# A change to a kernel

A Trainium2 kernel in Tile for eight cores. Each change is traced through the code before it is run; then its result is given, and at the end why.

## The inputs

From the reference program:

~~~python
kernel_name = 'mk_adaln_d1_jaxref_r4_7e2388'
~~~

The reference program's inputs, by name, type and shape, before any split over the cores:

~~~text
L0_attn_query: bfloat16 [4, 2048, 256]
L0_attn_Wq: bfloat16 [256, 256]
L0_attn_Wk: bfloat16 [256, 256]
L0_attn_Wv: bfloat16 [256, 256]
L0_attn_Wo: bfloat16 [256, 256]
L0_attn_lambda_q1: bfloat16 [8]
L0_attn_lambda_k1: bfloat16 [8]
L0_attn_lambda_q2: bfloat16 [8]
L0_attn_lambda_k2: bfloat16 [8]
L0_attn_subln_w: bfloat16 [16]
L0_ffn_weight: bfloat16 [256, 256]
L0_c: bfloat16 [4, 256]
L0_wmod: bfloat16 [256, 1536]
~~~

## The kernel

This version passes the check below.

~~~python
import contextlib
from collections import deque
import numpy as np
import concourse.bass as bass
from concourse import mybir
from concourse.libnrt import PhysicalAddress, get_dma_mask_from_physical, logical_to_physical_core_id
from concourse.masks import make_identity
F32 = mybir.dt.float32
BF16 = mybir.dt.bfloat16
I16 = mybir.dt.int16
I32 = mybir.dt.int32
AF = mybir.ActivationFunctionType
ALU = mybir.AluOpType
AX = mybir.AxisListType
LAMBDA_INIT = float(0.8 - 0.6 * np.exp(-0.3 * 12))
EPS = 1e-5
QSCALE = float(8 ** -0.5 * 128.0 * np.log2(np.e))
EXP_SCALE = float(np.log(2.0) / 128.0)
C0 = 2.015625
THETA = float(np.log2(0.33180817732757184))
T_BIAS = float(127 * 128 + 128.0 * THETA)
SUM_LO, SUM_HI = float(2.0 ** -60), float(2.0 ** 100)
def input_shard_spec():
    return {
        "L0_attn_query": (("core_a", "core_b"), None, None),
        "L0_c": (("core_a", "core_b"), None),
    }
def kernel(tc, ins, outs):
    nc = tc.nc
    out = outs[0]
    xq = ins["L0_attn_query"]
    pid = nc.partition_id()
    half = pid % 2
    with (
        tc.tile_pool(name="const", bufs=1) as cp,
        tc.tile_pool(name="work", bufs=2) as wp,
        tc.tile_pool(name="epool", bufs=8) as ep,
        tc.tile_pool(name="dpool", bufs=4) as dp,
        contextlib.ExitStack() as stack,
    ):
        PSUM = bass.MemoryType.PSUM
        nc.scalar.preload_act_table_set("natural_log_exp_and_others")
        x_t = [cp.tile([128, 8, 256], BF16, name=f"x{hx}") for hx in range(2)]
        wmod = cp.tile([128, 2, 1536], BF16, name="wmod")
        wmod_v = ins["L0_wmod"][:, :].rearrange("(o p) f -> p o f", p=128)
        cT = cp.tile([128, 2], BF16, name="cT")
        lamv = cp.tile([128, 4, 8], BF16, name="lamv")
        subrow = cp.tile([128, 16], BF16, name="subrow")
        def load_x(hx, j):
            src_off = half * 1024 if hx == 0 else (1 - half) * 1024
            xv = xq[0, bass.ds(src_off, 1024), :].rearrange("(p t) e -> p t e", p=128)
            nc.sync.dma_start(out=x_t[hx][:, 4 * j:4 * j + 4, :], in_=xv[:, 4 * j:4 * j + 4, :])
        def load_w(name, eng):
            t = cp.tile([128, 2, 256], BF16, name="n_" + name)
            eng.dma_start(out=t[:], in_=ins[name][:, :].rearrange("(o p) e -> p o e", p=128))
            return t
        nc.scalar.dma_start(out=cT[:], in_=ins["L0_c"][0, :].rearrange("(o p) -> p o", p=128),
                            allow_slow_non_contiguous=True)
        load_x(0, 0)
        wk_n = load_w("L0_attn_Wk", nc.sync)
        nc.sync.dma_start(out=wmod[:, :, 0:512], in_=wmod_v[:, :, 0:512])
        wq_n = load_w("L0_attn_Wq", nc.sync)
        wv_n = load_w("L0_attn_Wv", nc.sync)
        load_x(0, 1)
        load_x(1, 0)
        load_x(1, 1)
        for j, nm in enumerate(("q1", "k1", "q2", "k2")):
            nc.sync.dma_start(out=lamv[:, j, :],
                              in_=ins["L0_attn_lambda_" + nm][:].partition_broadcast(128))
        nc.sync.dma_start(out=subrow[:], in_=ins["L0_attn_subln_w"][:].partition_broadcast(128))
        nc.sync.dma_start(out=wmod[:, :, 512:1536], in_=wmod_v[:, :, 512:1536])
        wo_n = load_w("L0_attn_Wo", nc.sync)
        wf_n = load_w("L0_ffn_weight", nc.sync)
        ident = cp.tile([128, 128], BF16, name="ident")
        epsb = cp.tile([128, 1], F32, name="epsb")
        nc.gpsimd.memset(epsb[:], EPS)
        make_identity(nc, ident[:])
        mask4 = cp.tile([128, 4], F32, name="mask4")
        v_t = [cp.tile([128, 4, 16, 32], BF16, name=f"v{sc}") for sc in range(4)]
        v0_t = [cp.tile([128, 4, 16, 32], BF16, name=f"w{sc}") for sc in range(4)]
        ones = cp.tile([128, 128], F32, name="ones")
        onesb = cp.tile([128, 128], BF16, name="onesb")
        def v_pads(sc):
            for vt, one in ((v_t[sc], 1.0), (v0_t[sc], C0)):
                nc.gpsimd.memset(vt[:].bitcast(F32)[:, :, :, 8:16], 0.0)
                nc.gpsimd.memset(vt[:, :, :, 16:17], one)
        mod = cp.tile([128, 12], F32, name="mod")
        opc = cp.tile([128, 4], F32, name="opc")
        silu = cp.tile([128, 2], BF16, name="silu")
        kT = [cp.tile([128, 2, 512], BF16, name=f"kT{sc}") for sc in range(4)]
        qm = [cp.tile([128, 2, 4, 512], BF16, name=f"qm{t}") for t in range(2)]
        xTs = [cp.tile([128, 2, 512], BF16, name=f"xT{sc}") for sc in range(4)]
        qts = {}
        lnb = {}
        ps = {}
        def bank(name, tag="d", dt=F32):
            return ps["a"].tile([128, 512 if dt == F32 else 1024], dt, name=name, tag=tag)
        def rstd_of(dst, src, scale):
            nc.scalar.activation(dst, src, AF.Ln, bias=epsb[:, 0:1], scale=scale)
            nc.scalar.activation(dst, dst, AF.Exp, scale=-0.5)
        def mod_part(j0, j1, pmod):
            for j in range(j0, j1):
                for o in range(2):
                    nc.tensor.matmul(pmod[:, j:j + 1], lhsT=wmod[:, o, 128 * j:128 * j + 128],
                                     rhs=silu[:, o:o + 1], start=(o == 0), stop=(o == 1))
            nc.vector.tensor_copy(mod[:, j0:j1], pmod[:, j0:j1])
        def transpose_w(src, pt):
            for o in range(2):
                for e in range(2):
                    nc.tensor.transpose(pt[:, 256 * e + 128 * o:256 * e + 128 * o + 128],
                                        src[:, o, 128 * e:128 * e + 128], ident[:])
        def bn(sc, ts):
            if sc not in lnb:
                lnb[sc] = wp.tile([128, 4, 2], F32, name="mv")
            sts = [wp.tile([128, 6], F32, name="st", bufs=4) for t in ts]
            for t, st in zip(ts, sts):
                nc.vector.bn_stats(out=st[:], in_=x_t[sc // 2][:, (sc % 2) * 4 + t, :])
            for t, st in zip(ts, sts):
                nc.vector.bn_aggr(out=lnb[sc][:, t, :], in_=st[:])
        def ln_rstd(sc):
            mv = lnb[sc]
            rs = wp.tile([128, 4], F32, name="rs")
            rstd_of(rs[:], mv[:, :, 1], 1.0)
            lnb[sc] = (mv, rs)
        def ln_nmr(sc):
            mv, rs = lnb.pop(sc)
            nmr = wp.tile([128, 4], F32, name="nmr")
            nc.vector.scalar_tensor_tensor(out=nmr[:], in0=mv[:, :, 0], scalar=-1.0, in1=rs[:],
                                           op0=ALU.mult, op1=ALU.mult)
            return rs, nmr
        def ln_norm(sc, engs):
            rs, nmr = ln_nmr(sc)
            xh = wp.tile([128, 4, 256], BF16, name="xh")
            for t in range(4):
                engs[t].tensor_scalar(out=xh[:, t, :], in0=x_t[sc // 2][:, (sc % 2) * 4 + t, :],
                                      scalar1=rs[:, t:t + 1], scalar2=nmr[:, t:t + 1],
                                      op0=ALU.mult, op1=ALU.add)
            lnb[sc] = xh
        def x_tr(sc, px0, px1):
            xh = lnb.pop(sc)
            for e, px in ((0, px0), (1, px1)):
                for t in range(4):
                    nc.tensor.transpose(px[:, 128 * t:128 * t + 128], xh[:, t, 128 * e:128 * e + 128], ident[:])
        def x_affine(dst, px, e, k, on_act):
            if on_act:
                nc.scalar.activation(dst, px, AF.Identity, bias=mod[:, 3 * k + e:3 * k + e + 1],
                                     scale=opc[:, k + e:k + e + 1])
            else:
                nc.vector.tensor_scalar(out=dst, in0=px, scalar1=opc[:, k + e:k + e + 1],
                                        scalar2=mod[:, 3 * k + e:3 * k + e + 1], op0=ALU.mult, op1=ALU.add)
        def proj(dst, w, sc, f):
            for e in range(2):
                nc.tensor.matmul(dst, lhsT=w[:, 256 * e + 128 * f:256 * e + 128 * f + 128], rhs=xTs[sc][:, e, :],
                                 start=(e == 0), stop=(e == 1))
        def v_mm(pv, sc, tp):
            for t in range(2):
                for e in range(2):
                    nc.tensor.matmul(pv[:, 256 * t:256 * t + 256],
                                     lhsT=xTs[sc][:, e, 128 * (2 * tp + t):128 * (2 * tp + t) + 128],
                                     rhs=wvT[:, 256 * e:256 * e + 256], start=(e == 0), stop=(e == 1))
            return v_t[sc][:, 2 * tp:2 * tp + 2, :, 0:16], pv[:].rearrange("p (t h d) -> p t h d", t=2, d=16)
        def v0_of(sc):
            nc.gpsimd.tensor_scalar(out=v0_t[sc][:, :, :, 0:16], in0=v_t[sc][:, :, :, 0:16],
                                    scalar1=C0, scalar2=0.0, op0=ALU.mult, op1=ALU.add)
        def mask_q(eng, tch, c, i):
            eng.tensor_scalar(out=qm[tch][:, c, i, :], in0=qts[(tch, c)][:], scalar1=mask4[:, i:i + 1],
                              scalar2=0.0, op0=ALU.mult, op1=ALU.add)
        cf = cp.tile([128, 2], F32, name="cf")
        sg = cp.tile([128, 2], F32, name="sg")
        wkT = cp.tile([128, 512], BF16, name="wkT")
        wqT = cp.tile([128, 512], BF16, name="wqT")
        wvT = cp.tile([128, 512], BF16, name="wvT")
        pool_ops, vec_ops = nc.gpsimd, nc.vector
        ET = mybir.EngineType
        def manual():
            m = tc.manual_schedule(engines={ET.PE, ET.Activation, ET.DVE, ET.Pool})
            m.__enter__()
            return m
        order = [manual()]
        with tc.tile_pool(name="ps_p", bufs=1, space=PSUM) as pp:
            def pbank(name, dt=BF16):
                return pp.tile([128, 1024 if dt == BF16 else 512], dt, name=name)
            ptk, ptq, ptv = pbank("ptk"), pbank("ptq"), pbank("ptv")
            pmod = pbank("pmod0", F32)
            px0, px1 = pbank("px0"), pbank("px1")
            pk, pq = pbank("pk0", F32), pbank("pq0", F32)
            junk = cp.tile([128, 256], F32, name="junk")
            nc.vector.memset(junk[:], 0.0)
            def warm(n):
                for _ in range(n):
                    nc.tensor.matmul(pq[:], lhsT=junk[:, 0:64].bitcast(BF16), rhs=junk[:].bitcast(BF16),
                                     start=True, stop=True)
            warm(9)
            nc.vector.tensor_copy(cf[:], cT[:])
            nc.scalar.activation(sg[:], cf[:], AF.Exp, scale=-1.0)
            nc.vector.tensor_scalar(out=sg[:], in0=sg[:], scalar1=1.0, scalar2=3.0e38, op0=ALU.add, op1=ALU.min)
            nc.vector.reciprocal(out=sg[:], in_=sg[:])
            nc.vector.tensor_mul(silu[:], sg[:], cf[:])
            nc.vector.tensor_reduce(
                out=mask4[:], in_=ident[:].rearrange("p (r i d) -> p i r d", r=4, i=4),
                op=ALU.add, axis=AX.XY)
            nc.vector.tensor_scalar_mul(mask4[:], mask4[:], QSCALE)
            transpose_w(wk_n, ptk)
            nc.scalar.copy(wkT[:], ptk[:, 0:512])
            mod_part(0, 4, pmod)
            warm(6)
            bn(0, range(4))
            transpose_w(wq_n, ptq)
            ln_rstd(0)
            warm(4)
            ln_norm(0, (vec_ops, vec_ops, pool_ops, vec_ops))
            nc.vector.tensor_scalar_add(opc[:, 0:2], mod[:, 2:4], 1.0)
            nc.scalar.copy(wqT[:], ptq[:, 0:512])
            x_tr(0, px0, px1)
            x_affine(xTs[0][:, 0, :], px0[:, 0:512], 0, 0, False)
            x_affine(xTs[0][:, 1, :], px1[:, 0:512], 1, 0, True)
            proj(pk[:], wkT, 0, 0)
            proj(pq[:], wqT, 0, 0)
            nc.scalar.copy(kT[0][:, 0, :], pk[:])
            nc.vector.tensor_scalar_mul(qm[0][:, 0, 0, :], pq[:], mask4[:, 0:1])
            transpose_w(wv_n, ptv)
            nc.scalar.copy(wvT[:], ptv[:, 0:512])
            qts[(0, 0)] = wp.tile([128, 512], BF16, name="qt", bufs=4)
            nc.vector.tensor_copy(qts[(0, 0)][:], pq[:])
            v_pads(0)
            bn(1, range(4))
            every = cp.tile([128, 8, 1024], BF16, name="every")
        ps["a"] = stack.enter_context(tc.tile_pool(name="ps_a", bufs=1, space=PSUM, reuse_waits="tile"))
        ps_s = tc.tile_pool(name="ps_s", bufs=2, space=PSUM, reuse_waits="tile")
        ps["s"] = ps_s.__enter__()
        def prep_items(sc):
            def tr():
                px = bank("px", "d", BF16)
                x_tr(sc, px[:, 0:512], px[:, 512:1024])
                for e in range(2):
                    x_affine(xTs[sc][:, e, :], px[:, 512 * e:512 * e + 512], e, 0, False)
            def k0():
                pk = bank("pk")
                proj(pk[:], wkT, sc, 0)
                nc.vector.tensor_copy(kT[sc][:, 0, :], pk[:])
            return [tr, k0] + v_items(sc)
        def v_items(sc):
            def vv(tp):
                pv = bank("pv")
                nc.vector.tensor_copy(*v_mm(pv, sc, tp))
                if tp == 1:
                    v0_of(sc)
            return [lambda: vv(0), lambda: vv(1)]
        def k1(sc):
            pk = bank("pk")
            proj(pk[:], wkT, sc, 1)
            nc.vector.tensor_copy(kT[sc][:, 1, :], pk[:])
        def q_item(tch, c):
            pq = bank("pq")
            proj(pq[:], wqT, tch, c)
            qts[(tch, c)] = wp.tile([128, 512], BF16, name="qt", bufs=4)
            nc.vector.tensor_copy(qts[(tch, c)][:], pq[:])
        gate = cp.tile([128, 4], F32, name="gate")
        g_abs = cp.tile([128, 4], F32, name="g_abs")
        nlam = cp.tile([128, 1], F32, name="nlam")
        woT = cp.tile([128, 2, 256], BF16, name="woT")
        wfT = cp.tile([128, 2, 256], BF16, name="wfT")
        wo_s = cp.tile([128, 2, 256], BF16, name="wo_s")
        subs = cp.tile([128, 1], F32, name="subs")
        wabs = cp.tile([128, 2, 256], F32, name="wabs")
        wsum = cp.tile([128, 1], F32, name="wsum")
        wsc = cp.tile([128, 1], F32, name="wsc")
        hsc = cp.tile([128, 2], F32, name="hsc")
        gsc = cp.tile([128, 2], F32, name="gsc")
        tpos = cp.tile([128, 2, 256], BF16, name="tpos")
        tneg = cp.tile([128, 2, 256], BF16, name="tneg")
        def w_lam():
            lp = cp.tile([128, 2, 8], F32, name="lp")
            ls = cp.tile([128, 2], F32, name="ls")
            nc.vector.tensor_mul(lp[:, 0, :], lamv[:, 0, :], lamv[:, 1, :])
            nc.vector.tensor_mul(lp[:, 1, :], lamv[:, 2, :], lamv[:, 3, :])
            nc.vector.tensor_reduce(out=ls[:], in_=lp[:], op=ALU.add, axis=AX.X)
            nc.scalar.activation(ls[:], ls[:], AF.Exp)
            nc.vector.tensor_sub(nlam[:], ls[:, 1:2], ls[:, 0:1])
            nc.vector.tensor_scalar_add(nlam[:], nlam[:], -LAMBDA_INIT)
        def w_mod():
            mod_part(4, 12, bank("pmod"))
            nc.vector.tensor_scalar_add(opc[:, 2:4], mod[:, 8:10], 1.0)
        def w_gate():
            for k, j in ((0, 4), (2, 10)):
                g, ab = gate[:, k:k + 2], g_abs[:, k:k + 2]
                nc.vector.scalar_tensor_tensor(out=ab, in0=mod[:, j:j + 2], scalar=-1.0, in1=mod[:, j:j + 2],
                                               op0=ALU.mult, op1=ALU.max)
                nc.vector.tensor_scalar(out=g, in0=mod[:, j:j + 2], scalar1=0.0, scalar2=2.0,
                                        op0=ALU.is_ge, op1=ALU.mult)
            nc.vector.tensor_scalar_max(g_abs[:], g_abs[:], 0.25)
            nc.vector.scalar_tensor_tensor(out=gate[:], in0=gate[:], scalar=-1.0, in1=g_abs[:],
                                           op0=ALU.add, op1=ALU.mult)
        def w_sub():
            sel = cp.tile([128, 16], F32, name="sel")
            nc.vector.tensor_reduce(out=sel[:], in_=ident[:].rearrange("p (j d) -> p d j", d=16),
                                    op=ALU.add, axis=AX.X)
            nc.vector.tensor_mul(sel[:], sel[:], subrow[:])
            nc.vector.tensor_reduce(out=subs[:], in_=sel[:], op=ALU.add, axis=AX.X)
            nc.vector.tensor_scalar_mul(subs[:], subs[:], 1.0 - LAMBDA_INIT)
        def w_o1():
            for o in range(2):
                nc.vector.tensor_scalar_mul(wo_s[:, o, :], wo_n[:, o, :], gate[:, o:o + 1])
        def w_o2():
            pt = bank("pt", "d", BF16)
            transpose_w(wo_s, pt)
            nc.vector.tensor_scalar_mul(woT[:].rearrange("p e f -> p (e f)"), pt[:, 0:512], subs[:, 0:1])
        def w_f1():
            nc.vector.scalar_tensor_tensor(out=wabs[:], in0=wf_n[:], scalar=-1.0, in1=wf_n[:],
                                           op0=ALU.mult, op1=ALU.max)
        def w_f2():
            nc.vector.tensor_reduce(out=wsum[:], in_=wabs[:], op=ALU.add, axis=AX.XY)
        def w_f3():
            pws = bank("pws")
            nc.tensor.matmul(pws[:, 0:1], lhsT=ones[:], rhs=wsum[:], start=True, stop=True)
            nc.vector.tensor_scalar(out=wsc[:], in0=pws[:, 0:1], scalar1=1.0 / 65536.0, scalar2=EPS,
                                    op0=ALU.mult, op1=ALU.max)
            nc.vector.tensor_scalar_mul(hsc[:, 0:1], wsc[:], 0.5)
            nc.vector.tensor_scalar_mul(hsc[:, 1:2], wsc[:], -0.5)
            nc.vector.tensor_scalar_mul(gsc[:], gate[:, 2:4], wsc[:, 0:1])
        def w_f4():
            nc.vector.tensor_scalar(out=tpos[:], in0=wf_n[:], scalar1=hsc[:, 0:1], scalar2=None, op0=ALU.is_gt)
            nc.vector.tensor_scalar(out=tneg[:], in0=wf_n[:], scalar1=hsc[:, 1:2], scalar2=None, op0=ALU.is_lt)
        def w_f5():
            nc.vector.tensor_sub(tpos[:], tpos[:], tneg[:])
        def w_f6():
            for o in range(2):
                nc.vector.tensor_scalar_mul(tpos[:, o, :], tpos[:, o, :], gsc[:, o:o + 1])
        def w_f7():
            pt = bank("pt", "d", BF16)
            transpose_w(tpos, pt)
            nc.vector.tensor_copy(wfT[:].rearrange("p e f -> p (e f)"), pt[:, 0:512])
        def masks2(tch, c, i):
            mask_q(vec_ops, tch, c, i)
            mask_q(vec_ops, tch, c, i + 1)
        yt = [cp.tile([128, 4, 256], BF16, name=f"y{t}") for t in range(2)]
        x2 = cp.tile([128, 4, 256], F32, name="x2")
        an = cp.tile([128, 2, 16, 2, 16], BF16, name="an")
        aT = cp.tile([128, 2, 512], BF16, name="aT")
        recs = [cp.tile([128, 8, 16], F32, name=f"recs{t}") for t in range(2)]
        urgent, bg = deque(), deque()
        pair = {}
        def finish_group(tch, c, i, hf, av):
            nb = 16 if hf is None else 8
            bs = slice(0, 16) if hf is None else slice(8 * hf, 8 * hf + 8)
            ut = wp.tile([128, 16, 32], F32, name="ut", bufs=3)
            nc.vector.transpose(out=ut[:, 0:nb, :].rearrange("p b d -> p (b d)"), in_=av[:, 0:32 * nb])
            rec = recs[tch][:, 4 * c + i, bs]
            st = {}
            def even():
                nc.vector.reciprocal(out=rec, in_=ut[:, 0:nb, 16])
                pair[0] = wp.tile([128, 16, 16], F32, name="un0")
                nc.vector.tensor_mul(pair[0][:, 0:nb, :], ut[:, 0:nb, 0:16],
                                     rec.unsqueeze(2).to_broadcast([128, nb, 16]))
            def odd():
                nc.vector.reciprocal(out=rec, in_=ut[:, 0:nb, 16])
                un = wp.tile([128, 16, 16], F32, name="un1")
                nc.vector.scalar_tensor_tensor(out=un[:, 0:nb, :], in0=ut[:, 0:nb, 0:16], scalar=nlam[:, 0:1],
                                               in1=rec.unsqueeze(2).to_broadcast([128, nb, 16]),
                                               op0=ALU.mult, op1=ALU.mult)
                st["un"] = un
            def odd2():
                at = wp.tile([128, 16, 16], F32, name="at")
                nc.vector.tensor_add(at[:, 0:nb, :], pair[0][:, bs, :], st["un"][:, 0:nb, :])
                st["at"] = at[:, 0:nb, :]
            def odd3():
                sq = wp.tile([128, 16, 16], F32, name="sq", bufs=1)
                nc.vector.tensor_mul(sq[:, 0:nb, :], st["at"], st["at"])
                ms = wp.tile([128, 16], F32, name="ms")
                nc.vector.tensor_reduce(out=ms[:, 0:nb], in_=sq[:, 0:nb, :], op=ALU.add, axis=AX.X)
                st["ms"] = ms[:, 0:nb]
            def odd4():
                rstd_of(st["ms"], st["ms"], 1.0 / 16.0)
            def odd5():
                nc.vector.tensor_mul(an[:, c, bs, i // 2, :], st["at"],
                                     st["ms"].unsqueeze(2).to_broadcast([128, nb, 16]))
            def odd6():
                nc.vector.transpose(out=aT[:, c, 32 * bs.start:32 * bs.stop],
                                    in_=an[:, c, bs].rearrange("p b i d -> p (b i d)"))
            urgent.extend([even] if i % 2 == 0 else [odd, odd2, odd3, odd4, odd5] + ([odd6] if i == 3 else []))
        flags = [cp.tile([128, 1], I32, name=f"flag{t}") for t in range(2)]
        okc = cp.tile([128, 128], BF16, name="okc")
        oks = [cp.tile([128, 4], BF16, name=f"oks{t}") for t in range(2)]
        okrow = cp.tile([1, 256], BF16, name="okrow")
        oktot = cp.tile([1, 1], F32, name="oktot")
        ROWS_OK = 2 * 128.0 * 128.0 - 0.5
        def check_rows(tch, k, a, b):
            rv = recs[tch][:].rearrange("p g b -> p (g b)")[:, a:b]
            for bound, op in ((1.0 / SUM_HI, ALU.is_ge), (1.0 / SUM_LO, ALU.is_le)):
                nc.vector.tensor_scalar(out=okc[:, a:b], in0=rv, scalar1=bound, scalar2=None, op0=op, op1=ALU.add,
                                        accum_out=oks[tch][:, k:k + 1])
                k += 1
        def check_early():
            check_rows(0, 0, 0, 128)
            nc.sync.dma_start(out=okrow[0:1, :], in_=oks[0][:, 0:2])
        def check_early2():
            nc.vector.tensor_reduce(out=oktot[:], in_=okrow[:], op=ALU.add, axis=AX.X)
            nc.vector.tensor_scalar(out=flags[0][0:1, :], in0=oktot[:], scalar1=ROWS_OK, scalar2=None, op0=ALU.is_lt)
        def check_late(p):
            for k in range(4):
                nc.tensor.matmul(p[:, 0:1], lhsT=onesb[:], rhs=oks[1][:, k:k + 1], start=(k == 0), stop=(k == 3))
            nc.vector.tensor_scalar(out=flags[1][:], in0=p[:, 0:1], scalar1=ROWS_OK, scalar2=None, op0=ALU.is_lt)
        def guarded(tch, sp, dd):
            coef = cp.tile([128, 2], F32, name=f"coef{tch}")
            m4 = cp.tile([128, 4], F32, name=f"m4_{tch}")
            nmx = cp.tile([128, 1], F32, name=f"nmx{tch}")
            rc = cp.tile([128, 2, 16], F32, name=f"rc{tch}")
            zero = cp.tile([128, 32], BF16, name=f"zero{tch}")
            dg = [t[:].bitcast(F32).rearrange("p e f -> p (e f)") for t in xTs]
            flat = wmod[:].rearrange("p o f -> p (o f)")
            kc, qg = flat[:, 0:2048], flat[:, 2048:2560]
            qs, ks, vs = (flat[:, 2560 + 128 * k:2688 + 128 * k] for k in range(3))
            vg = x_t[1][:].rearrange("p t e -> p (t e)").rearrange("p (s r d) -> p s r d", s=16, r=4)
            ebs = [t[:].rearrange("p e f -> p (e f)") for t in (wo_s, tpos, tneg)]
            ut = wabs[:].rearrange("p e f -> p (e f)").rearrange("p (b d) -> p b d", d=32)
            un, at, sq = (t[:].bitcast(F32).rearrange("p o e -> p (o e)").rearrange("p (b d) -> p b d", d=16)
                          for t in (wk_n, wq_n, wv_n))
            nc.vector.memset(coef[:, 0:1], 1.0)
            nc.vector.tensor_copy(coef[:, 1:2], nlam[:])
            nc.vector.memset(zero[:], 0.0)
            with tc.For_i(0, 2) as c, tc.For_i(0, 2) as ii:
                for sc in range(4):
                    nc.vector.tensor_copy(kc[:, 512 * sc:512 * sc + 512],
                                          kT[sc][:].rearrange("p c s -> p (c s)")[:, bass.ds(c * 512, 512)])
                    for r in range(4):
                        nc.vector.tensor_copy(
                            vg[:, 4 * sc:4 * sc + 4, r, :],
                            v_t[sc][:].rearrange("p s h d -> p s (h d)")[:, :, bass.ds(c * 256 + ii * 32 + 64 * r, 32)])
                nc.vector.memset(at, 0.0)
                with tc.For_i(0, 2) as j:
                    nc.vector.tensor_copy(qg, qm[tch][:].rearrange("p c i t -> p (c i t)")[
                        :, bass.ds(c * 2048 + ii * 1024 + j * 512, 512)])
                    with tc.For_i(0, 4) as tt:
                        nc.vector.tensor_copy(qs, qg[:, bass.ds(tt * 128, 128)])
                        for r in range(4):
                            rows = slice(32 * r, 32 * r + 32)
                            for sc in range(4):
                                nc.tensor.matmul(sp[sc % 3], lhsT=qs[rows, :], rhs=kc[rows, 512 * sc:512 * sc + 512],
                                                 start=True, stop=True)
                                nc.vector.tensor_reduce(out=m4[:, sc:sc + 1], in_=sp[sc % 3], op=ALU.max, axis=AX.X)
                            nc.vector.tensor_reduce(out=nmx[:], in_=m4[:], op=ALU.max, axis=AX.X, negate=True)
                            nc.vector.tensor_scalar_mul(dg[r][:, bass.ds(tt * 128, 128)], ident[:], nmx[:, 0:1])
                    for r in range(4):
                        nc.tensor.matmul(dd[32 * r:32 * r + 32, :], lhsT=zero[:], rhs=qg, start=True, stop=False,
                                         skip_group_check=True)
                    with tc.For_i(0, 16) as s:
                        nc.vector.tensor_copy(ks, kc[:, bass.ds(s * 128, 128)])
                        nc.vector.tensor_copy(vs, vg[:, bass.ds(s, 1), :, :].rearrange("p s r d -> p (s r d)"))
                        for r in range(4):
                            rows = slice(32 * r, 32 * r + 32)
                            p, eb = sp[r % 3], ebs[r % 3]
                            nc.tensor.matmul(p, lhsT=ks[rows, :], rhs=qg[rows, :],
                                             start=True, stop=False)
                            nc.tensor.matmul(p, lhsT=ones[:], rhs=dg[r], start=False, stop=True)
                            nc.scalar.activation(eb, p, AF.Exp, scale=EXP_SCALE)
                            nc.tensor.matmul(dd[rows, :], lhsT=vs[:, 32 * r:32 * r + 32],
                                             rhs=eb, start=False, stop=False, skip_group_check=True)
                    for r in range(4):
                        nc.tensor.matmul(dd[32 * r:32 * r + 32, :], lhsT=zero[:], rhs=qg, start=False, stop=True,
                                         skip_group_check=True)
                    nc.vector.transpose(out=ut.rearrange("p b d -> p (b d)"), in_=dd)
                    nc.vector.reciprocal(out=rc[:, 0, :], in_=ut[:, :, 16])
                    nc.vector.tensor_scalar_mul(rc[:, 0, :], rc[:, 0, :], coef[:, bass.ds(j, 1)])
                    nc.vector.tensor_mul(un, ut[:, :, 0:16], rc[:, 0, :].unsqueeze(2).to_broadcast([128, 16, 16]))
                    nc.vector.tensor_add(at, at, un)
                nc.vector.tensor_mul(sq, at, at)
                nc.vector.tensor_reduce(out=rc[:, 1, :], in_=sq, op=ALU.add, axis=AX.X)
                rstd_of(rc[:, 1, :], rc[:, 1, :], 1.0 / 16.0)
                nc.vector.tensor_mul(an[:, bass.ds(c, 1), :, bass.ds(ii, 1), :].rearrange("p c b i d -> p (c b) (i d)"),
                                     at, rc[:, 1, :].unsqueeze(2).to_broadcast([128, 16, 16]))
            for c in range(2):
                nc.vector.transpose(out=aT[:, c, :], in_=an[:, c].rearrange("p b i d -> p (b i d)"))
        def epi_items(tch):
            mv = {}
            def po(t):
                p = bank("po")
                for k in range(2):
                    for e in range(2):
                        nc.tensor.matmul(p[:, 256 * k:256 * k + 256],
                                         lhsT=aT[:, e, 128 * (t + k):128 * (t + k) + 128], rhs=woT[:, e, :],
                                         start=(e == 0), stop=(e == 1))
                nc.vector.tensor_tensor(out=x2[:, t:t + 2, :], in0=p[:].rearrange("p (t f) -> p t f", t=2),
                                        in1=x_t[0][:, 4 * tch + t:4 * tch + t + 2, :], op=ALU.add)
            def stats(t):
                if t == 0:
                    mv["mv"] = wp.tile([128, 4, 2], F32, name="mv")
                st = wp.tile([128, 6], F32, name="st", bufs=4)
                nc.vector.bn_stats(out=st[:], in_=x2[:, t, :])
                nc.vector.bn_aggr(out=mv["mv"][:, t, :], in_=st[:])
            def scal():
                lnb["x2"] = mv["mv"]
                ln_rstd("x2")
            def scal2():
                mv["rs"], mv["nmr"] = ln_nmr("x2")
                mv["xh"] = wp.tile([128, 4, 256], BF16, name="xh")
            def norm(t):
                nc.vector.tensor_scalar(out=mv["xh"][:, t, :], in0=x2[:, t, :],
                                        scalar1=mv["rs"][:, t:t + 1], scalar2=mv["nmr"][:, t:t + 1],
                                        op0=ALU.mult, op1=ALU.add)
            def tr():
                lnb["x2"] = mv["xh"]
                px = bank("px", "d", BF16)
                x_tr("x2", px[:, 0:512], px[:, 512:1024])
                mv["xT"] = wp.tile([128, 2, 512], BF16, name="xT", bufs=1)
                for e in range(2):
                    x_affine(mv["xT"][:, e, :], px[:, 512 * e:512 * e + 512], e, 2, False)
            def pf(t):
                p = bank("pf")
                for k in range(2):
                    for e in range(2):
                        nc.tensor.matmul(p[:, 256 * k:256 * k + 256],
                                         lhsT=mv["xT"][:, e, 128 * (t + k):128 * (t + k) + 128], rhs=wfT[:, e, :],
                                         start=(e == 0), stop=(e == 1))
                nc.vector.tensor_tensor(out=yt[tch][:, t:t + 2, :], in0=p[:].rearrange("p (t f) -> p t f", t=2),
                                        in1=x2[:, t:t + 2, :], op=ALU.add)
            return ([(2, lambda: po(0)), (1, lambda: po(2))] + [(0, lambda t=t: stats(t)) for t in range(4)]
                    + [(0, scal), (0, scal2)] + [(0, lambda t=t: (norm(t), norm(t + 1))) for t in (0, 2)]
                    + [(1, tr), (1, lambda: pf(0)), (1, lambda: pf(2))])
        def epi_last(tch, pt, accs):
            pxs = [pt.tile([128, 1024], BF16, name=f"pxl{t}") for t in range(2)]
            mv = cp.tile([128, 4, 2], F32, name="mvl")
            rs = cp.tile([128, 4], F32, name="rsl")
            nmr = cp.tile([128, 4], F32, name="nmrl")
            xh = wp.tile([128, 4, 256], BF16, name="xh")
            xT = wp.tile([128, 2, 512], BF16, name="xT", bufs=1)
            def part(t, e, start, stop):
                nc.tensor.matmul(accs[t], lhsT=aT[:, e, 128 * t:128 * t + 128], rhs=woT[:, e, :],
                                 start=start, stop=stop)
            def early(ts):
                for t in ts:
                    nc.tensor.matmul(accs[t], lhsT=ident[:], rhs=x_t[0][:, 4 * tch + t, :], start=True, stop=False)
                    part(t, 0, False, False)
            def z(ts):
                for t in ts:
                    part(t, 1, False, True)
            def a(t):
                st = wp.tile([128, 6], F32, name="st", bufs=4)
                nc.vector.bn_stats(out=st[:], in_=accs[t])
                nc.vector.bn_aggr(out=mv[:, t, :], in_=st[:])
                rstd_of(rs[:, t:t + 1], mv[:, t, 1:2], 1.0)
            def b(t):
                nc.vector.scalar_tensor_tensor(out=nmr[:, t:t + 1], in0=mv[:, t, 0:1], scalar=-1.0,
                                               in1=rs[:, t:t + 1], op0=ALU.mult, op1=ALU.mult)
                nc.scalar.activation(xh[:, t, :], accs[t], AF.Identity, bias=nmr[:, t:t + 1],
                                     scale=rs[:, t:t + 1])
                for e in range(2):
                    nc.tensor.transpose(pxs[t % 2][:, 128 * e:128 * e + 128],
                                        xh[:, t, 128 * e:128 * e + 128], ident[:])
            def c(t):
                for e in range(2):
                    x_affine(xT[:, e, 128 * t:128 * t + 128], pxs[t % 2][:, 128 * e:128 * e + 128], e, 2, e == 1)
                for e in range(2):
                    nc.tensor.matmul(accs[t], lhsT=xT[:, e, 128 * t:128 * t + 128], rhs=wfT[:, e, :],
                                     start=False, stop=(e == 1), skip_group_check=True)
            def d(t):
                nc.scalar.copy(yt[tch][:, t, :], accs[t])
            def tail_pair():
                for t in (2, 3):
                    st = wp.tile([128, 6], F32, name="st", bufs=4)
                    nc.vector.bn_stats(out=st[:], in_=accs[t])
                    nc.vector.bn_aggr(out=mv[:, t, :], in_=st[:])
                rstd_of(rs[:, 2:4], mv[:, 2:4, 1], 1.0)
            def tail_pair2():
                for t in (2, 3):
                    nc.vector.tensor_scalar(out=xh[:, t, :], in0=accs[t], scalar1=mv[:, t, 0:1],
                                            scalar2=rs[:, t:t + 1], op0=ALU.subtract, op1=ALU.mult)
                    for e in range(2):
                        nc.tensor.transpose(pxs[t % 2][:, 128 * e:128 * e + 128],
                                            xh[:, t, 128 * e:128 * e + 128], ident[:])
                c(2)
                c(3)
                d(2)
                nc.vector.tensor_copy(yt[tch][:, 3, :], accs[3])
            return early, z, tail_pair, tail_pair2, (a, b, c, d), [px[:].bitcast(F32) for px in pxs]
        def opened(pieces):
            return tc.collective(replica_groups=[list(range(8))], shared_outs=[every[:]], sems=pieces,
                                 alternate_barrier_sems=True)
        def send(tch, pieces, cm):
            w = 4 // pieces
            with contextlib.ExitStack() as closing:
                cc, cm = cm
                closing.push(cm.__exit__)
                for arm in tc.SwitchCoreId([ET.Pool]):
                    rank = arm.logical % 8
                    phys = [logical_to_physical_core_id(arm.logical - rank + r, arm.node_id_4 & 1, trn_type="TRN2")
                            for r in range(8)]
                    masks = [get_dma_mask_from_physical(phys[r], phys[0]) for r in range(8)]
                    if rank:
                        pa = PhysicalAddress.from_phys(phys[0], node_id=arm.node_id_4)
                        for h in range(pieces):
                            cc.remote_dma(every[:, rank, 256 * w * h:256 * w * h + 256 * w],
                                          yt[tch][:, w * h:w * h + w, :].rearrange("p t f -> p (t f)"),
                                          remote_sem=cc.sems[h], pid=pa.pnc, routing_id=pa.rid,
                                          dma_engine_mask=masks[rank])
                    else:
                        cc.wait_entry_barrier(synchronizes=[])
                        for h in range(pieces):
                            cc.wait_inc(cc.sems[h], sum(m.bit_count() for m in masks[1:]),
                                        acquire=[every[:, 1:8, 256 * w * h:256 * w * h + 256 * w]])
            ov = out[:, :, :].rearrange("b (h p t) f -> p (b h) t f", h=2, p=128)
            def own(h):
                t0 = 4 * tch + w * h
                nc.sync.dma_start(out=ov[:, 0, t0:t0 + w, :], in_=yt[tch][:, w * h:w * h + w, :])
            def others(h):
                t0 = 4 * tch + w * h
                nc.sync.dma_start(out=ov[:, 1:8, t0:t0 + w, :],
                                  in_=every[:, 1:8, 256 * w * h:256 * w * h + 256 * w]
                                  .rearrange("p r (t f) -> p r t f", t=w))
            for h0 in range(0, pieces, 2):
                for fn in (own, others):
                    for h in (h0, h0 + 1):
                        fn(h)
        def run_guarded(tch, sp, dd, then=None):
            unsafe = nc.values_load(flags[tch][0:1, 0:1], min_val=0, max_val=1)
            with tc.If(unsafe > 0):
                guarded(tch, sp, dd)
                if then:
                    then()
        steps = []
        first = [(s, r) for s in range(16) for r in range(4)]
        for j in range(0, 64, 3):
            steps.append(((0, 0, 0, None), first[j:j + 3], None))
        n_first = len(steps)
        groups = [(tch, c, i, None) for tch in range(2) for c in range(2) for i in range(4)][1:-1]
        groups += [(1, 1, 3, hf) for hf in range(2)]
        LAST = groups[-1]
        todo = {}
        def next_step(with_dve):
            if not todo:
                if not groups:
                    return None
                key = groups.pop(0)
                ns = 16 if key[3] is None else 8
                dve = deque((s, (s + 1) % 4 if key == LAST else key[2]) for s in range(ns))
                if key == LAST:
                    for _ in range(3):
                        dve.pop()
                act = deque((s, r) for s in range(ns) for r in range(4) if (s, r) not in dve)
                todo.update(key=key, act=act, dve=dve)
            act, dve = todo["act"], todo["dve"]
            mine = [act.popleft() for _ in range(min(3, len(act)))]
            while len(mine) < 3 and dve:
                mine.append(dve.popleft())
            step = (todo["key"], mine, dve.popleft() if with_dve and dve else None)
            if not act and not dve:
                todo.clear()
            return step
        LAG = 6
        ex = {}
        dve_t = {}
        avs = {}
        left = {}
        ready = {}
        def halves(key, s):
            hf = key[3]
            if hf is None:
                return [(s, slice(0, 512), slice(0, 512))]
            return [(2 * s + k, slice(256 * k, 256 * k + 256), slice(256 * hf, 256 * hf + 256)) for k in range(2)]
        def s_mm(dst, key, s, r):
            tch, c, i, _ = key
            for st, cols, toks in halves(key, s):
                nc.tensor.matmul(dst[:, cols],
                                 lhsT=kT[st // 4][32 * r:32 * r + 32, c, 128 * (st % 4):128 * (st % 4) + 128],
                                 rhs=qm[tch][32 * r:32 * r + 32, c, i, toks], start=True, stop=True)
        def act_scores(n):
            key, items, dv = steps[n]
            sp = ps["s"].tile([128, 3, 512], F32, name="sp", tag="s")
            for k, (s, r) in enumerate(items):
                s_mm(sp[:, k, :], key, s, r)
            return sp
        def act_exp(n, sp):
            m = len(steps[n][1])
            et = ep.tile([128, 3, 512], BF16, name="et")
            nc.scalar.activation(et[:, 0:m, :], sp[:, 0:m, :], AF.Exp, scale=EXP_SCALE)
            ex[n] = et
        def dve_scores(n):
            key, items, dv = steps[n]
            sd = bank("sd")
            s_mm(sd[:], key, *dv)
            return sd
        def dve_exp(n, sd):
            if "t" not in dve_t:
                dve_t["t"] = dp.tile([128, 2, 512], I16, name="ti", bufs=2)
                dve_t["who"] = []
            k = len(dve_t["who"])
            dve_t["who"].append(n)
            nc.vector.tensor_scalar(out=dve_t["t"][:, k, :], in0=sd[:], scalar1=T_BIAS, scalar2=0.0,
                                    op0=ALU.add, op1=ALU.max)
            return k == 1 or (steps[n][0] == LAST and not todo.get("dve"))
        def dve_powers(on_dve):
            ti, who = dve_t.pop("t"), dve_t.pop("who")
            m = len(who)
            fi = dp.tile([128, 2, 512], I16, name="fi", bufs=2)
            nc.vector.tensor_scalar(out=fi[:, 0:m, :], in0=ti[:, 0:m, :], scalar1=0x7F, scalar2=0x3F80,
                                    op0=ALU.bitwise_and, op1=ALU.bitwise_or)
            gi = dp.tile([128, 2, 512], I16, name="gi")
            qq = dp.tile([128, 2, 512], BF16, name="qq")
            def square(eng):
                eng.tensor_tensor(out=qq[:, 0:m, :], in0=ti[:, 0:m, :].bitcast(BF16),
                                  in1=fi[:, 0:m, :].bitcast(BF16), op=ALU.mult)
            if on_dve:
                square(nc.vector)
            nc.vector.tensor_scalar(out=gi[:, 0:m, :], in0=ti[:, 0:m, :], scalar1=0x7F80, scalar2=None,
                                    op0=ALU.bitwise_and)
            if not on_dve:
                square(nc.gpsimd)
            for d, n in enumerate(who):
                dve_t[n] = (gi[:, d, :].bitcast(BF16), qq[:, d, :])
        dve_t.update(pool_busy=-1)
        def av_mm(n, s, r, lhs, rhs, more=False):
            key = steps[n][0]
            tch, c, i, hf = key
            if key not in avs:
                avs[key] = bank("av", "a")
                left[key] = [16 if hf is None else 8] * 4
            first = left[key][r] == (16 if hf is None else 8) and not more
            if not more:
                left[key][r] -= 1
            stop = left[key][r] == 0 and (more or lhs is v_t)
            parts = halves(key, s)
            for k, (st, cols, toks) in enumerate(parts):
                nc.tensor.matmul(avs[key][32 * r:32 * r + 32, 0:cols.stop - cols.start],
                                 lhsT=lhs[st // 4][:, st % 4, (16 * c + 4 * r + i) // 2, :],
                                 rhs=rhs[:, cols], start=first and k == 0, stop=stop and k == len(parts) - 1)
        def av_act(n):
            for k, (s, r) in enumerate(steps[n][1]):
                av_mm(n, s, r, v_t, ex[n][:, k, :])
            del ex[n]
        def av_dve(n):
            if steps[n][2] is not None:
                g, qv = dve_t.pop(n)
                av_mm(n, *steps[n][2], v0_t, g)
                av_mm(n, *steps[n][2], v_t, qv, True)
        def av_done(n):
            key = steps[n][0]
            if left[key] == [0] * 4:
                left[key] = None
                finish_group(*key, avs[key])
                if key == (0, 1, 3, None):
                    bg.extend([(0, check_early)] + [(0, lambda: None)] * 2 + [(0, check_early2)]
                              + [(0, lambda: None)] * 2 + [(3, None)])
                    bg.extend(epi_items(0))
                    bg.append((0, send0))
        def send0():
            dve_t["pool_busy"] = now[0] + 8
            cm = opened(2)
            send(0, 2, (cm.__enter__(), cm))
        now = [0]
        P, V = pool_ops, vec_ops
        p1, p2, p3 = prep_items(1), prep_items(2), prep_items(3)
        v0i = v_items(0)
        def bn_at(sc, t):
            return lambda: bn(sc, (t,))
        def rstd_at(sc):
            return lambda: ln_rstd(sc)
        def norm_at(sc):
            return lambda: ln_norm(sc, (P, P, P, P))
        slot = [
            [rstd_at(1), bn_at(2, 0), v0i[0]],
            [norm_at(1), bn_at(2, 1), v0i[1], lambda: v_pads(1)],
            [bn_at(2, 2), lambda: k1(0)],
            [bn_at(2, 3), p1[0]],
            [bn_at(3, 0), p1[1]],
            [rstd_at(2), bn_at(3, 1), p1[2], lambda: v_pads(2)],
            [norm_at(2), bn_at(3, 2), p1[3]],
            [bn_at(3, 3), lambda: k1(1)],
            [p2[0]],
            [rstd_at(3), p2[1], lambda: v_pads(3)],
            [norm_at(3), p2[2]],
            [p2[3]],
            [lambda: k1(2), lambda: mask_q(V, 0, 0, 1)],
            [p3[0]],
            [p3[1]],
            [p3[2]],
            [p3[3]],
            [lambda: k1(3), lambda: mask_q(V, 0, 0, 2)],
            [lambda: q_item(0, 1), lambda: mask_q(V, 0, 0, 3)],
            [lambda: q_item(1, 0), lambda: (nc.gpsimd.memset(ones[:], 1.0), nc.gpsimd.memset(onesb[:], 1.0))],
            [lambda: q_item(1, 1), lambda: nc.gpsimd.memset(every[:].bitcast(F32), 0.0)],
            [],
        ]
        bg.append((0, w_lam))
        for i in (0, 2):
            bg.append((0, lambda i=i: masks2(0, 1, i)))
        bg.extend([(1, w_mod), (0, w_gate), (0, w_sub), (0, w_o1), (1, w_o2), (0, w_f1), (0, w_f2), (1, w_f3),
                   (0, w_f4), (0, w_f5), (0, w_f6), (1, w_f7)])
        for c in range(2):
            for i in (0, 2):
                bg.append((0, lambda c=c, i=i: masks2(1, c, i)))
        act_at, dve_at = {}, {}
        ends = set()
        def plan(n):
            if n >= n_first and not todo:
                ends.add(n + LAG)
            lag = 2 if n < n_first else LAG
            if steps[n][0] == LAST:
                state.setdefault("last", n)
                act_at.setdefault(n + max(2, LAG - (n - state["last"]) // 2), []).append(n)
            else:
                act_at.setdefault(n + lag, []).append(n)
            dve_at.setdefault(n + lag, []).append(n)
        def avs_of(n):
            for m in act_at.pop(n, []):
                av_act(m)
            for m in dve_at.pop(n, []):
                av_dve(m)
                av_done(m)
        state = {}
        n = 0
        while True:
            if n >= n_first:
                soon = [k for k, _ in list(bg)[0:2]]
                head = soon[0] if soon else 0
                wants = (head == 1 and not state.get("free")) or (head == 2 and not urgent)
                wants = wants and n not in ends and n + 1 not in ends
                step = next_step(not wants)
                if step is None:
                    break
                steps.append(step)
            plan(n)
            now[0] = n
            sp = act_scores(n)
            free = n > n_first and steps[n - 1][2] is None
            sd = dve_scores(n - 1) if n > n_first and not free else None
            act_exp(n, sp)
            busy = dve_exp(n - 1, sd) if sd is not None else False
            avs_of(n)
            if busy:
                near_end = todo.get("key", LAST) == LAST and len(todo.get("dve", ())) < 5 and not groups
                dve_powers(near_end or n <= dve_t["pool_busy"])
            if n < n_first:
                for fn in slot[n]:
                    fn()
            elif not busy:
                if bg and bg[0][0] == 3:
                    bg.popleft()
                    sp3 = ps["s"].tile([128, 3, 512], F32, name="sp", tag="s")
                    run_guarded(0, [sp3[:, k, :] for k in range(3)], bank("gd")[:])
                elif free and bg and bg[0][0]:
                    bg.popleft()[1]()
                elif urgent:
                    for _ in range(2 if steps[n][0] == LAST else 1):
                        if urgent:
                            urgent.popleft()()
                elif bg and not bg[0][0]:
                    bg.popleft()[1]()
            state["free"] = n >= n_first and steps[n][2] is None
            n += 1
        n_steps = n
        ps_s.__exit__(None, None, None)
        pt = stack.enter_context(tc.tile_pool(name="ps_t", bufs=1, space=PSUM, reuse_waits="tile"))
        if steps[n_steps - 1][2] is not None:
            dve_exp(n_steps - 1, dve_scores(n_steps - 1))
        if "t" in dve_t:
            dve_powers(True)
        assert not bg
        accs = [pt.tile([128, 512], F32, name=f"acc{t}")[:, 0:256] for t in range(4)]
        early, z, tail_pair, tail_pair2, stages, scratch = epi_last(1, pt, accs)
        a, b, c, d = stages
        def redo():
            early(range(4))
            z((0, 1))
            for fn in stages:
                for t in (0, 1):
                    fn(t)
        def take(k):
            for _ in range(k):
                urgent.popleft()()
        cm1 = opened(4)
        cm1 = (cm1.__enter__(), cm1)
        take(len(urgent))
        avs_of(n_steps)
        early((0, 1))
        z((0, 1))
        a(0)
        a(1)
        for n in range(n_steps + 1, n_steps + LAG + 1):
            avs_of(n)
        check_rows(1, 0, 0, 120)
        assert len(urgent) == 6
        early((2, 3))
        b(0)
        b(1)
        take(1)
        check_rows(1, 2, 120, 128)
        take(3)
        check_late(bank("pc"))
        c(0)
        c(1)
        take(2)
        d(0)
        d(1)
        run_guarded(1, scratch + [bank("ga", "a")[:]], bank("gd")[:], redo)
        z((2, 3))
        tail_pair()
        tail_pair2()
        order[0].__exit__(None, None, None)
        send(1, 4, cm1)
~~~

## The check

Each version is built for the chip and then run in the instruction-level simulator with its race detector on. The run must end, and the outputs must be finite and agree with the reference within bounds. A version can fail by a data race, a semaphore race, a deadlock, NaN or inf, wrong values, a read of memory that it has not written, or a refusal by the build. The simulator fills memory that was never written with NaN and refuses most reads of bytes that still belong to an earlier tile. Tile gives a tile its slot at its first write; tiles of one tag take their slots in the order in which the code first writes them, while other ready work may be reordered; a deadlock over slots is found when the kernel is built. The race detector takes semaphore waits and drains, with what follows from them, as order. Queue order serves between TensorE's matmuls and transposes, except in the row-tile case below; on another engine it does not order a compute instruction's write after an earlier compute instruction's read, whatever the distance. It also counts as data races, when nothing orders them, two engines on one PSUM bank and 32-partition quadrant, reads included; two matmuls from different row tiles of one tiling mode into one bank and quadrant; and two Pool instructions in which different Q7 cores both read or both write the same 16 partitions, the cores being counted from each operand's start partition. A wait on an engine's compute instruction covers its earlier compute instructions. Most reads of SBUF or PSUM bytes last written under another tensor's name are refused, padding included.

## Change 1, to the kernel above

~~~diff
--- before.py
+++ after.py
@@ -79,6 +79,8 @@
         v_t = [cp.tile([128, 4, 16, 32], BF16, name=f"v{sc}") for sc in range(4)]
         v0_t = [cp.tile([128, 4, 16, 32], BF16, name=f"w{sc}") for sc in range(4)]
         ones = cp.tile([128, 128], F32, name="ones")
+        zero = cp.tile([128, 32], BF16, name="zero")
+        wfill = cp.tile([128, 512], BF16, name="wfill")
         onesb = cp.tile([128, 128], BF16, name="onesb")
         def v_pads(sc):
             for vt, one in ((v_t[sc], 1.0), (v0_t[sc], C0)):
@@ -405,7 +407,6 @@
             m4 = cp.tile([128, 4], F32, name=f"m4_{tch}")
             nmx = cp.tile([128, 1], F32, name=f"nmx{tch}")
             rc = cp.tile([128, 2, 16], F32, name=f"rc{tch}")
-            zero = cp.tile([128, 32], BF16, name=f"zero{tch}")
             dg = [t[:].bitcast(F32).rearrange("p e f -> p (e f)") for t in xTs]
             flat = wmod[:].rearrange("p o f -> p (o f)")
             kc, qg = flat[:, 0:2048], flat[:, 2048:2560]
@@ -417,7 +418,6 @@
                           for t in (wk_n, wq_n, wv_n))
             nc.vector.memset(coef[:, 0:1], 1.0)
             nc.vector.tensor_copy(coef[:, 1:2], nlam[:])
-            nc.vector.memset(zero[:], 0.0)
             with tc.For_i(0, 2) as c, tc.For_i(0, 2) as ii:
                 for sc in range(4):
                     nc.vector.tensor_copy(kc[:, 512 * sc:512 * sc + 512],
@@ -731,6 +731,12 @@
                 g, qv = dve_t.pop(n)
                 av_mm(n, *steps[n][2], v0_t, g)
                 av_mm(n, *steps[n][2], v_t, qv, True)
+            elif n >= n_first:
+                lf = left.get(steps[n][0]) or [0] * 4
+                full = 16 if steps[n][0][3] is None else 8
+                for r in [r for r in range(4) if 0 < lf[r] < full][0:1]:
+                    nc.tensor.matmul(avs[steps[n][0]][32 * r:32 * r + 32, 0:32 * full], lhsT=zero[:],
+                                     rhs=wfill[:, 0:32 * full], start=False, stop=False)
         def av_done(n):
             key = steps[n][0]
             if left[key] == [0] * 4:
@@ -739,12 +745,16 @@
                 if key == (0, 1, 3, None):
                     bg.extend([(0, check_early)] + [(0, lambda: None)] * 2 + [(0, check_early2)]
                               + [(0, lambda: None)] * 2 + [(3, None)])
-                    bg.extend(epi_items(0))
+                    items = epi_items(0)
+                    bg.extend(items[:-3] + [(0, open0)] + items[-3:])
                     bg.append((0, send0))
         def send0():
-            dve_t["pool_busy"] = now[0] + 8
+            dve_t["pool_busy"] = now[0] + 2
+            send(0, 2, cm0.pop())
+        cm0 = []
+        def open0():
             cm = opened(2)
-            send(0, 2, (cm.__enter__(), cm))
+            cm0.append((cm.__enter__(), cm))
         now = [0]
         P, V = pool_ops, vec_ops
         p1, p2, p3 = prep_items(1), prep_items(2), prep_items(3)
@@ -775,7 +785,7 @@
             [p3[3]],
             [lambda: k1(3), lambda: mask_q(V, 0, 0, 2)],
             [lambda: q_item(0, 1), lambda: mask_q(V, 0, 0, 3)],
-            [lambda: q_item(1, 0), lambda: (nc.gpsimd.memset(ones[:], 1.0), nc.gpsimd.memset(onesb[:], 1.0))],
+            [lambda: q_item(1, 0), lambda: (nc.gpsimd.memset(ones[:], 1.0), nc.gpsimd.memset(onesb[:], 1.0), nc.gpsimd.memset(zero[:], 0.0), nc.gpsimd.memset(wfill[:], 0.0))],
             [lambda: q_item(1, 1), lambda: nc.gpsimd.memset(every[:].bitcast(F32), 0.0)],
             [],
         ]
~~~

### Trace

1. The diff, hunk by hunk.
 - Two const tiles are added: `zero` [128,32] BF16 (64 bytes per partition) and `wfill` [128,512] BF16 (1024 bytes).
 - `guarded` loses its own `zero{tch}` tile and the DVE memset of it.
 - `av_dve` gains an `elif` that issues a matmul of `zero` by `wfill` into `avs[steps[n][0]]` (tag "a" PSUM bank), quadrant r.
 - `av_done` places `open0` before the last three `epi_items`. `send0` now uses `cm0.pop()`, and `pool_busy` is `now[0] + 2`.
 - `slot[19]` gains Pool memsets of `zero` and `wfill`.

2. Who writes `zero` and `wfill` before the first read? `first` has 64 entries taken by threes, so `n_first` is 22 and `slot` has indices 0 to 21. Index 19 runs `nc.gpsimd.memset(zero[:], 0.0)` and `nc.gpsimd.memset(wfill[:], 0.0)` over all their bytes. The filler needs `n >= n_first` for its step, and that step is consumed at trip 22+6=28 or later. `guarded` runs later still. Both tiles have bufs=1 with one use each, and the engine change from Pool to PE is a dependency that Tile turns into a semaphore. Pool writes SBUF here, which is legal. Both memsets start at partition 0, so the Q7 core split is the same as their neighbours' and they write distinct tiles.

3. Does `guarded` still get its zeros? Its `lhsT=zero[:]` now resolves to the enclosing function's tile, [128,32] BF16 as before. Nothing else writes that name. The deleted memset ordered only the deleted tile's readers. The read inside `tc.If` depends on a write made before the block, like the reads of `ones`.

4. Can the filler index a missing entry? `left.get(steps[n][0]) or [0] * 4` gives zeros when the key is absent, and also after `left[key] = None` in `av_done`. The filter `0 < lf[r] < full` then selects nothing. When some r passes, `left[key]` was decremented, so `avs[key]` exists. A finished key's bank, already read by `nc.vector.transpose` in `finish_group`, is never written by a filler.

5. Is the accumulation group of quadrant r open? `av_mm` sets `start` on the first call for r, when the count equals 16 (or 8), then decrements it. With lf[r] = 15 the start is issued; with lf[r] = 1 one more item is due, and `stop` needs `left[key][r] == 0`. A DVE item reaching 0 issues v0 without stop, then the `more=True` matmul with stop, both within one `av_dve` call, so no filler falls between. The filler with `start=False, stop=False` is therefore always inside an open group of that quadrant.

6. Do its columns match? For a full group the output is 0:512 and the AV matmuls use `cols` 0:512. For a half group full=8, so columns are 0:256, and `halves` gives parts of width 256 whose outputs both begin at 0. The first call with `start` covers those same columns. The Trainium skill's PSUM page states that a matmul without `first_mm` accumulates where the bit is set; all filler columns were set by the first matmul, so the filler adds 0·0 = 0.

7. Could the filler collide? `zero[:]` has 128 contraction rows, as do the `v_t` slices, so it is no narrower row tile. Its column tile is 32r, the same as the AV matmul's. TensorE instructions on the bank are in queue order, which the TensorE page supports: matmuls start and complete in program order. The only other reader is the DVE transpose, after `left == [0]*4`, and Tile tracks that bank. M=32 and N=512 fit one bank.

8. Does the last group behave? For LAST, `act_at` can precede `dve_at`, so `av_act(m)` may run trips earlier than `av_dve(m)`. At `av_dve(m)` with no DVE item, lf may be partly zero; only quadrants still positive are chosen. When all quadrants are zero but `left` is not yet None, the list is empty. No filler lands after a stop.

9. Is the collective opened and used consistently? `items[-3:]` is `tr`, `pf(0)`, `pf(2)`, so `open0` follows the norms and comes after the `(3, None)` guard. `cm0.append((cm.__enter__(), cm))` matches the unpacking `cc, cm = cm` in `send`. The order in `bg` puts `open0` before `send0`, so `cm0` has one entry at the pop. `closing.push(cm.__exit__)` closes it before `cm1` is opened, since `assert not bg` precedes `cm1 = opened(4)`. The two contexts never nest.

10. Does the earlier opening expose `every` or `yt[0]`? `every` was zeroed on Pool in slot 20, and nobody touches it between `open0` and `send0`; it is declared as `shared_outs`, so the ready signal follows its memset. `yt[0]` is written by `pf` after the opening, but `remote_dma` is traced after `pf(2)`, so the read waits. `cm1` is likewise opened long before its `yt[1]` is complete. Pool squares may lie in the window; they touch `ti`, `fi`, `qq` only.

11. Can `now[0] + 2` deadlock? Rank 0's Pool may wait in `wait_inc` with a `square` queued behind it, so PE waits for `qq`. From rank 0 the senders on ranks 1 to 7 need only its ready signal, which was issued at `open0` before the wait. Their sends do not need rank 0's later squares. `qq` and `gi` have 4 slots, released by PE readers once Pool resumes, so this is delay and no cycle.

12. Does one more `bg` item break `assert not bg`? After key (0,1,3) about 120 steps remain. About half are busy, leaving about 60 slots against roughly 32 urgent items. The 17 zero-kind `bg` items, `open0` included, fit in the rest, and the five matmul items get their own free steps. `len(urgent) == 6` comes from the last half group alone, after `take(len(urgent))`.

13. Is there space? The growth is 1088 bytes less two removed 64-byte tiles. The const tiles sum to about 130 kB, work 24 kB, epool 24.6 kB and dpool 24.6 kB, near 203.5 kB of about 213 kB usable. The margin exceeds 9 kB.

14. Weighing: no fault was followed to a failure. The riskiest new access is the filler into the open AV bank, closed by `0 < lf[r] < full` and zeros on both operands. Next is the early opening, for which the builder's rules inside a collective window are not printed. The forecast is a pass.

Verdict before the run: it passes the check (chance of passing: 86 in 100).

### Result

The version passed the check.

## Why change 1 passed

A near version read memory that it had not written, or went out of bounds:

~~~text
concourse.bass_interp.WorkerFailure: Worker process crashed during simulation: 1 (exit code 1), 2 (exit code 1), 3 (exit code 1), 4 (exit code 1), 5 (exit code 1), 6 (exit code 1), 7 (exit code 1), 8 (exit code 1)
Worker 1 raised RuntimeError: Attempt to read data for psum tensor av_3687 (id: 368) accessed memory that's potentially conflicting with
- av_3212 (line 99, id: 333)
(The other workers' errors are in this exception's `raised`, and on stderr.)
~~~

From that version to this one:

~~~diff
--- before.py
+++ after.py
@@ -732,8 +732,10 @@
                 av_mm(n, *steps[n][2], v0_t, g)
                 av_mm(n, *steps[n][2], v_t, qv, True)
-            elif n >= n_first and any(left.get(steps[n][0]) or ()):
-                r = max(range(4), key=lambda r: left[steps[n][0]][r])
-                nc.tensor.matmul(avs[steps[n][0]][32 * r:32 * r + 32, 0:512], lhsT=zero[:], rhs=wfill[:],
-                                 start=False, stop=False)
+            elif n >= n_first:
+                lf = left.get(steps[n][0]) or [0] * 4
+                full = 16 if steps[n][0][3] is None else 8
+                for r in [r for r in range(4) if 0 < lf[r] < full][0:1]:
+                    nc.tensor.matmul(avs[steps[n][0]][32 * r:32 * r + 32, 0:32 * full], lhsT=zero[:],
+                                     rhs=wfill[:, 0:32 * full], start=False, stop=False)
         def av_done(n):
             key = steps[n][0]
~~~

The place most likely to break is the filler matmul in `av_dve`, issued with `start=False` into a PSUM bank that an earlier `av` tile used. The rule from the message is that the simulator refuses most reads under a tile's name of bytes still belonging to an earlier tile, and a matmul with `start=False` reads what it adds to. The PSUM skill page adds that a matmul without `first_mm` accumulates where the bit is set.

Two guards keep it inside this tile. `0 < lf[r] < full` picks only a quadrant whose `start` matmul has been issued and whose last item has not. `0:32 * full` limits a half group to 0:256, the width its own matmuls write. Both operands are zero, so the sum is unchanged.

The near version had neither guard. `max(range(4), ...)` picks the quadrant with most items left, which can be one still at 16 or 8, not yet started. It also wrote `0:512`, although half groups fill only 256 columns. Its message names `av_3687` against the older `av_3212`, the same tag "a" with one slot. The message does not say which of the two gaps fired, but the printed loop does. Once the `(3, None)` item is taken, `head == 2` with `urgent` empty leaves the first step of group `(1, 0, 2)` without a DVE item, so quadrant 2 still stands at 16 when `max` picks it. The column gap could fire only later, in the half groups; this version's lines close both. The near version's fault on a chip is not run.

The trace in hindsight. The forecast was right. Steps 4 to 6 decided it: only a started, unfinished quadrant, and only written columns.

Step 11 is false: "Rank 0's Pool may wait in `wait_inc`". By default the call only declares a coming count and holds no engine; later accesses to the `acquire=` buffers wait. No cycle arises there either way.

Step 12 is false: "The 17 zero-kind `bg` items". They are 16: six around the check, eight from `epi_items`, `open0` and `send0`; `(3, None)` is not zero-kind.

Step 14 leaves builder rules for an early collective open as unprinted; the pass settles that doubt for this kernel. Step 12's slot count was an estimate, and the pass shows `assert not bg` held.

To carry over. When a dummy matmul with `start=False` is added to an open accumulation bank, check that its quadrant already had its `start` matmul from this tile, that its last one is still due, and that its columns stay within those written.
